# A change to a kernel

A Trainium2 kernel in raw Bass. Each change is traced through the code before it is run; then its result is given, and at the end why.

## The inputs

From the reference program:

~~~python
kernel_name = 'mk_lm_tower_d1_tok_ids256_r4_664faf'
~~~

The reference program's inputs, by name, type and shape:

~~~text
x: int32 [2, 2048]
L0_tok_emb_2: float32 [125000, 64]
L0_tok_emb_3: float32 [125000, 64]
L0_tok_emb_4: float32 [125000, 64]
L0_attn_Wk1: float32 [64, 64]
L0_attn_bk1: float32 [64]
L0_attn_Wk2: float32 [64, 64]
L0_attn_bk2: float32 [64]
L0_attn_Wq1: float32 [64, 64]
L0_attn_bq1: float32 [64]
L0_attn_Wq2: float32 [64, 64]
L0_attn_bq2: float32 [64]
L0_attn_Wv: float32 [64, 64]
L0_attn_bv: float32 [64]
L0_attn_ln_w: float32 [64]
L0_attn_ln_b: float32 [64]
L0_attn_Wo: float32 [64, 64]
L0_attn_bo: float32 [64]
L0_ffn_w1s: float32 [255, 64]
L0_ffn_b1s: float32 [255]
L0_ffn_w2s: float32 [255, 64, 64]
L0_ffn_b2s: float32 [255, 64]
~~~

## The kernel

This version passes the check below. Parts that the changes do not touch are left out, as marked.

~~~python
from contextlib import ExitStack
import concourse.bass as bass
from concourse import mybir
F32 = mybir.dt.float32
BF16 = mybir.dt.bfloat16
I32 = mybir.dt.int32
ALU = mybir.AluOpType
ACT = mybir.ActivationFunctionType
AXX = mybir.AxisListType.X
P = 128
B, T, D = 2, 2048, 64
K = 64
VOCAB = 125000
PRIME = 31
EPS = 1e-5
NT = B * T // P
TB = T // P
GT = 4
HP = GT // 2
NG = NT // GT
GN = GT * P
HN = HP * P
PAR = 64
NW = 9
GW = 32
MEAN, DEV, TOKEN = D, D + 1, D + 2
PW = D + 4
CH = 8
NQ = PAR // 4
NB = 3
OVP = 32
SLOTS = PAR * NT * P
OV0 = PAR * P
FAR = 1 << 16
BEYOND = 1 << 20
LOOP = 13
TWO_PI = 6.283185
ROUND = 12582912.0
W01, W23, W45, W7, W6 = 0, 2, 10, 42, 106
NBLK = 170
COLUMNS = [("ID", P), ("MASK", P), ("IOTA", P), ("FREQ", 1), ("OFF", 1), ("ROUND", 1), ("EPS", NG // B * 3 * GT), ("W1", P), ("W2", P),
# ... lines 42 to 44 left out
C = {}
C_ALL = 0
# ... lines 47 to 49 left out
def states(n):
    return n - n // TB
class Chain:
    def __init__(self, eng, sem):
        self.eng, self.sem, self.n = eng, sem, 0
    def put(self, ins):
        self.n += 1
        ins.then_inc(self.sem, 1)
    def settle(self):
        self.eng.wait_ge(self.sem, self.n)
def build(nc, x, emb2, emb3, emb4, small, nodes, paths, out):
    with ExitStack() as ctx:
        def sb(name, shape, dt=F32):
            return ctx.enter_context(nc.sbuf_tensor(name, shape, dt))
        def psum(name, shape):
            return ctx.enter_context(nc.psum_tensor(name, shape, F32))
        def sem(name):
            return ctx.enter_context(nc.semaphore(name))
        def sems(names):
            return [sem(n) for n in names.split()]
# ... lines 70 to 76 left out
        def const(name, rows=P, n=None):
            return cw[0:rows, C[name]:C[name] + (n or dict(COLUMNS)[name])]
        ident, mask, iota = const("ID"), const("MASK"), const("IOTA")
        tri64 = sb("tri64", [P, P], BF16)
        ones64 = sb("ones64", [P, P], BF16)
        onesb = sb("onesb", [P, P], BF16)
        iotab = sb("iotab", [1, GT, PAR], BF16)
        sel = sb("sel", [P, 5, P], BF16)
        claw = sb("claw", [P, P], BF16)
        w1d = sb("w1d", [P, P])
        lnwo = sb("lnwo", [D, D])
        lnb64 = sb("lnb64", [D, P])
        wvt = sb("wvt", [D, P])
        hcat = sb("hcat", [D, P])
        wpd = sb("wpd", [P, 2 * P])
        wqd = sb("wqd", [P, P])
        xi = sb("xi", [NT, 3 + P], I32)
        xf = sb("xf", [NT, 3 + P])
        hs = sb("hs", [NT, 3, P])
        hq = sb("hq", [NT, 3, P])
        idx = sb("idx", [P, 3, NT], I32)
        emb = sb("emb", [P, NT, 3, D])
        tsum = sb("tsum", [P, 2, GT, D])
        bn = sb("bn", [P, 3 * GT, 6])
        mv = sb("mv", [P, 3 * GT, 2])
        rv, ry, ra, rb = (sb(n, [P, 3 * GT]) for n in ("rv", "ry", "ra", "rb"))
        ri = sb("ri", [P, 3 * GT], I32)
        nbias = sb("nbias", [P, GT])
        xp = sb("xp", [P, 2, GT, D])
        h2 = sb("h2", [P, NT, D])
        xT = sb("xT", [P, 2, HN])
        hid = sb("hid", [P, GN])
        scratch = sb("scratch", [P, 5 * 2 * GN])
        ph, pu, pr = (scratch[:, n * 2 * GN:(n + 1) * 2 * GN].rearrange("p (a s) -> p a s", a=2) for n in range(3))
        pn = ph
        feat = sb("feat", [P, 2, 2, GN])
        kft = sb("kft", [P, GT, P])
        pt = sb("pt", [P, GT, P])
        st = sb("st", [P, 2 * GT, D])
        yT = sb("yT", [P, HN])
        xfin = sb("xfin", [P, GT, D])
        fT = sb("fT", [P, HN])
        bits = sb("bits", [P, HN], BF16)
        pay = sb("pay", [P, NT, PW])
        one = sb("one", [P, NT, PAR], BF16)
        lsum = sb("lsum", [P, PAR], BF16)
        lpart = sb("lpart", [P, PAR], BF16)
        rtmp = sb("rtmp", [P, GT, PAR])
        row0 = sb("row0", [P, GT])
        idx1 = sb("idx1", [P, NT], I32)
        wf = sb("wf", [P, NBLK, D])
        path = sb("path", [D + 1, PAR, GW])
        xs = emb[:].rearrange("p t j d -> p (t j d)")[:, 0:PAR * PW].rearrange("p (a w) -> p a w", w=PW)
        xov = sb("xov", [P, OVP, PW])
        xo4 = sb("xo4", [P, 4, PW])
        xq = sb("xq", [P, 4, 2, D])
        gq = sb("gq", [P, 4, GW], BF16)
# ... lines 134 to 159 left out
        slots = nc.dram_tensor("slots", (SLOTS, PW), F32, kind="Internal").ap()
        s_ids, s_ident, s_small, s_wf, s_slot0, s_path, s_xs = sems("s_ids s_ident s_small s_wf s_slot0 s_path s_xs")
        g_clear, dv = sems("g_clear dv")
        d_hash, p_hash, d_idx, d_fold, p_fold, d_wvt, p_wp, d_ready = sems("d_hash p_hash d_idx d_fold p_fold d_wvt p_wp d_ready")
        g_emb = [sem(f"g_emb{g}") for g in range(NG)]
        g_scat = [sem(f"g_scat{g}") for g in range(NG)]
        d_ln1, d_phase, d_mask, d_state, d_keep, d_h2, d_xf = sems("d_ln1 d_phase d_mask d_state d_keep d_h2 d_xf")
        d_bits, d_one, d_rank, d_slot, d_count = sems("d_bits d_one d_rank d_slot d_count")
        p_xT, p_q, p_hid, p_sc, p_phk, p_phq, p_inc, p_y, p_wp2 = sems("p_xT p_q p_hid p_sc p_phk p_phq p_inc p_y p_wp2")
        p_kft, p_hT, p_node, p_mis, p_rank = sems("p_kft p_hT p_node p_mis p_rank")
        a_xp, a_xT, a_hid, a_tk, a_tq, a_turn, a_sin, a_kft, a_yT, a_fT, a_pay = sems(
            "a_xp a_xT a_hid a_tk a_tq a_turn a_sin a_kft a_yT a_fT a_pay")
        p_cnt, d_ovc, p_ovi, d_cmp, p_pg, d_pg, d_ovx = sems("p_cnt d_ovc p_ovi d_cmp p_pg d_pg d_ovx")
        g_ovq, g_load, g_xov, d_roi = sems("g_ovq g_load g_xov d_roi")
# ... lines 174 to 177 left out
        def bc_mid(ap, shape):
            return ap.unsqueeze(1).to_broadcast(shape)
        def tile(t):
            return slice(t * P, (t + 1) * P)
        def tiles(g):
            return slice(g * GT, (g + 1) * GT)
        def half(h):
            return slice(h * D, (h + 1) * D)
        ids = x.rearrange("b t -> (b t)")
        xps, qps = xq0[:, 0:HN], xq0[:, HN:2 * HN]
        hps, nodeps = hs0[:, 0:HN], hs0[:, HN:2 * HN]
        yps, incps = yp[:, 0, 0:HN], yp[:, 0, HN:2 * HN].rearrange("p (t d) -> p t d", t=GT)
        wps = yp[:, 1].rearrange("p (t w) -> p t w", t=GT)
        misps, rankps = mr[:, 0:GT * PAR], mr[:, GT * PAR:2 * GT * PAR]
# ... lines 192 to 201 left out
        def _(sp):
# ... lines 203 to 215 left out
            for n in range(4):
                b0, b1 = n * quarter, min(NBLK, (n + 1) * quarter)
                sp.wait_ge(g_emb[n + 2], 16 * 3 * GT)
                sp.dma_start(wf[:, b0:b1, :].rearrange("p b d -> p (b d)"), nodes[:, b0 * D:b1 * D]).then_inc(s_wf, 16)
# ... lines 220 to 233 left out
            def gather(g):
                for t in range(g * GT, (g + 1) * GT):
                    for j, table in enumerate((emb2, emb3, emb4)):
                        pool.indirect_dma_start(emb[:, t, j, :], None, table,
                                                bass.IndirectOffsetOnAxis(idx[:, j, t:t + 1], 0)).then_inc(g_emb[g], 16)
            def scatter(g):
                pool.wait_ge(d_slot, g + 1)
                pool.wait_ge(a_pay, g + 1)
                for t in range(g * GT, (g + 1) * GT):
                    pool.indirect_dma_start(slots, bass.IndirectOffsetOnAxis(idx1[:, t:t + 1], 0), pay[:, t, :], None,
                                            bounds_check=SLOTS - 1, oob_is_err=False).then_inc(g_scat[g], 16)
# ... lines 245 to 257 left out
                pool.tensor_copy(ovq[:], ovx[:, bass.ds(j * 4, 4)]).then_inc(g_ovq, 1)
                pool.wait_ge(g_ovq, j + 1)
                pool.sem_inc(g_step, 1)
                for n in range(4):
                    pool.indirect_dma_start(xo4[:, n, :].bitcast(I32), None, slots.bitcast(I32), bass.IndirectOffsetOnAxis(ovq[:, n:n + 1], 0),
                                            bounds_check=SLOTS - 1, oob_is_err=False).then_inc(g_load, 16)
                pool.wait_ge(g_load, j * 64 + 64)
                pool.tensor_copy(xov[:, bass.ds(j * 4, 4), :], xo4[:]).then_inc(g_xov, 1)
                pool.wait_ge(g_xov, j + 1)
            for n in range(PAR):
                if n % 4 == 0:
                    pool.wait_ge(d_y, n // 4 + 1)
                pool.indirect_dma_start(rows_out, bass.IndirectOffsetOnAxis(roi[:, n:n + 1], 0), ys[:, n, :], None,
                                        bounds_check=B * T - 1, oob_is_err=False).then_inc(g_out, 16)
            with pool.Fori(0, nq) as j:
                pool.wait_ge(d_yov, j + 1)
                pool.sem_inc(g_step, 1)
                for n in range(4):
                    pool.indirect_dma_start(rows_out, bass.IndirectOffsetOnAxis(io4[:, n:n + 1], 0), yo4[:, n, :], None,
                                            bounds_check=B * T - 1, oob_is_err=False).then_inc(g_ov, 16)
                pool.wait_ge(g_ov, j * 64 + 64)
                pool.sem_inc(g_turn, 1)
            pool.wait_ge(g_out, 16 * PAR)
        @block.scalar
        def _(act):
            act.wait_ge(s_small, 16)
            def centre(g):
                act.wait_ge(d_ln1, g + 1)
                if g >= 2:
                    act.wait_ge(p_y, g - 1)
                for t in range(GT):
                    ins = act.activation(xp[:, g % 2, t, :], tsum[:, g % 2, t, :], ACT.Identity, bias=nbias[:, t:t + 1], scale=ry[:, t:t + 1])
                ins.then_inc(a_xp, 1)
            def turn_x(g):
                act.wait_ge(p_xT, g + 1)
                act.copy(xT[:, g % 2, :], xps).then_inc(a_xT, 1)
            def hidden(g):
                act.wait_ge(p_hid, g + 1)
                act.activation(hid[:].rearrange("q (a h s) -> q h a s", h=2, s=P), mm[:, :, 0:HN].rearrange("q h (a s) -> q h a s", s=P),
                               ACT.Gelu, bias=const("B1")).then_inc(a_hid, 1)
            def phases(g):
                act.wait_ge(p_phk, g + 1)
                act.activation(ph[:, 0, :], mm[:, 1, :], ACT.Tanh, bias=const("B2K")).then_inc(a_tk, 1)
                act.wait_ge(p_phq, g + 1)
                act.activation(ph[:, 1, :], mm[:, 0, :], ACT.Tanh, bias=const("B2Q")).then_inc(a_tq, 1)
                act.wait_ge(a_tk, g + 1)
                act.wait_ge(a_tq, g + 1)
                act.activation(pu[:], ph[:], ACT.Identity, bias=const("OFF"), scale=const("FREQ")).then_inc(a_turn, 1)
                act.wait_ge(a_turn, 2 * g + 1)
                act.activation(pn[:], pu[:], ACT.Identity, bias=const("ROUND")).then_inc(a_turn, 1)
            def features(g):
                act.wait_ge(d_phase, g + 1)
                if g >= 2:
                    act.wait_ge(p_y, g - 1)
                act.activation(feat[:, g % 2], pr[:], ACT.Sin, scale=-TWO_PI).then_inc(a_sin, 1)
            def turn_k(g):
                act.wait_ge(p_kft, g + 1)
                if g:
                    act.wait_ge(p_inc, g)
                act.copy(kft[:], mm[:, 1, :].rearrange("p (t f) -> p t f", t=GT)).then_inc(a_kft, 1)
            def turn_y(g):
                act.wait_ge(p_y, g + 1)
                if g:
                    act.wait_ge(p_wp2, g)
                act.copy(yT[:], yps).then_inc(a_yT, 1)
            def turn_f(g):
                act.wait_ge(p_hT, g + 1)
                if g:
                    act.wait_ge(p_node, g)
                act.copy(fT[:], hps).then_inc(a_fT, 1)
                act.wait_ge(d_xf, g + 1)
                act.wait_ge(g_clear, 2)
                act.copy(pay[:, tiles(g), 0:D], xfin[:]).then_inc(a_pay, 1)
            for k in range(NG + 4):
                if 0 <= k - 1 < NG:
                    features(k - 1)
                    turn_k(k - 1)
                if k < NG:
                    centre(k)
                    turn_x(k)
                    hidden(k)
                if 0 <= k - 3 < NG:
                    turn_f(k - 3)
                if 0 <= k - 1 < NG:
                    turn_y(k - 1)
                if k < NG:
                    phases(k)
            def turn_pages(q):
                act.wait_ge(p_x, q + 1)
                if q >= NB:
                    act.wait_ge(d_z, 4 * (q - NB + 1))
                    act.wait_ge(p_lg, q - NB + 1)
                xT4 = tp[0:D, :].rearrange("p (a b) -> p a b", a=4)
                act.copy(xb[0:D, q % NB], xT4)
                act.copy(x1[0:D, q % NB], xT4)
                act.copy(x1[D:P, q % NB], xT4).then_inc(a_x, 1)
            def gates(q):
                act.wait_ge(p_lg, q + 1)
                if q:
                    act.wait_ge(d_g, q)
                act.copy(s6[:], lgps[:, P:2 * P])
                act.activation(la[:], lgps[:, 0:P], ACT.Abs).then_inc(a_lg, 1)
                act.wait_ge(a_lg, q + 1)
                act.activation(ge[:], la[:], ACT.Gelu).then_inc(a_act, 1)
            def split(q):
                act.wait_ge(d_g, q + 1)
                act.copy(g16[:], g32[:]).then_inc(a_g16, 1)
            def split_rest(q):
                act.wait_ge(d_gr, q + 1)
                if q:
                    act.wait_ge(d_gT, q)
                act.copy(gr16[:], gr32[:]).then_inc(a_gr16, 1)
            def results(q):
                act.wait_ge(p_mm, q + 1)
                if q:
                    act.wait_ge(p_y2, q)
                act.copy(yTs[:], zps).then_inc(a_y, 1)
# ... lines 375 to 401 left out
        def _(pe):
            pe.wait_ge(s_ident, 16)
            pe.wait_ge(d_hash, 1)
            for j in range(3):
                last = pe.transpose(xq0[:, j * NT:(j + 1) * NT], hs[:, j, :], ident[0:NT, 0:NT])
            last.then_inc(p_hash, 1)
            pe.wait_ge(s_small, 16)
# ... lines 409 to 412 left out
            pe.wait_ge(d_fold, 1)
            pe.matmul(mm[:, 1, 0:D], hh, ident[0:D, 0:D], start=True, stop=False)
            pe.matmul(mm[:, 1, 0:D], lnb64[:], const("WO", D), start=False, stop=False)
            pe.matmul(mm[:, 1, 0:D], const("MEANROW", 1), const("BO", 1), start=False, stop=True)
# ... lines 417 to 419 left out
            def scores(g):
                pe.wait_ge(a_sin, g + 1)
                pe.wait_ge(a_tk, g + 1)
                for t in range(GT):
                    last = pe.transpose(mm[:, 1, tile(t)], feat[:, g % 2, 0, tile(t)], ident)
                last.then_inc(p_kft, 1)
                if g:
                    pe.wait_ge(d_mask, g)
                for t in range(GT):
                    last = pe.matmul(sc[:, t, :], feat[:, g % 2, 0, tile(t)], feat[:, g % 2, 1, tile(t)], start=True, stop=True)
                last.then_inc(p_sc, 1)
            def ranks(g):
                pe.wait_ge(d_one, g + 1)
                if g:
                    pe.wait_ge(d_rank, g)
                    pe.wait_ge(d_count, g)
                own = one[:, tiles(g), :].rearrange("p t c -> p (t c)")
                pe.matmul(rankps, tri64[:], own, start=True, stop=False)
                for u in range(GT - 1):
                    pe.matmul(rankps[:, (u + 1) * PAR:], ones64[:], bc_mid(one[:, g * GT + u, :], [P, GT - 1 - u, PAR]), start=False, stop=False)
                if g:
                    pe.matmul(rankps, ones64[:], bc_mid(lsum[:], [P, GT, PAR]), start=False, stop=False)
                pe.matmul(rankps, onesb[0:1, :], iotab[:].rearrange("p t c -> p (t c)"), start=False, stop=True).then_inc(p_rank, 1)
            def turn_x(g):
                pe.wait_ge(a_xp, g + 1)
                if g:
                    pe.wait_ge(a_xT, g)
                    pe.wait_ge(d_keep, g)
                for p in range(HP):
                    last = pe.transpose(xps[:, tile(p)], xp[:, g % 2, 2 * p:2 * p + 2, :].rearrange("q t d -> q (t d)"), ident)
                last.then_inc(p_xT, 1)
            def increments(g):
                pe.wait_ge(a_kft, g + 1)
                if g:
                    pe.wait_ge(a_yT, g)
                    pe.wait_ge(d_state, states(g * GT))
                for t in range(GT):
                    if (g * GT + t + 1) % TB:
                        last = pe.matmul(incps[:, t, :], kft[:, t, :], xp[:, g % 2, t, :], start=True, stop=True)
                last.then_inc(p_inc, 1)
            def base_hidden(g):
                pe.wait_ge(a_xT, g + 1)
                if g == 0:
                    pe.wait_ge(d_ready, 1)
                for p in range(HP):
                    last = pe.matmul(qps[:, tile(p)], xT[:, g % 2, tile(p)], wqd[:], start=True, stop=True)
                last.then_inc(p_q, 1)
                if g:
                    pe.wait_ge(a_kft, g)
                    pe.wait_ge(a_tq, g)
                for h in range(2):
                    last = pe.matmul(mm[:, h, 0:HN], w1d[half(h), :], xT[half(h), g % 2, :], start=True, stop=True)
                last.then_inc(p_hid, 1)
            def turn_h(g):
                pe.wait_ge(d_xf, g + 1)
                if g:
                    pe.wait_ge(a_fT, g)
                    pe.wait_ge(d_bits, g)
                for p in range(HP):
                    last = pe.transpose(hps[:, tile(p)], xfin[:, 2 * p:2 * p + 2, :].rearrange("q t d -> q (t d)"), ident)
                last.then_inc(p_hT, 1)
            def attend(g):
                pe.wait_ge(d_mask, g + 1)
                pe.wait_ge(d_state, states((g + 1) * GT))
                for p in range(HP):
                    pair = [(h, 2 * p + h, g * GT + 2 * p + h) for h in range(2)]
                    for h, t, n in pair:
                        last = pe.matmul(yps[half(h), tile(p)], xp[:, g % 2, t, :], pt[:, t, :], start=True, stop=(n % TB == 0))
                    for h, t, n in pair:
                        if n % TB:
                            last = pe.matmul(yps[half(h), tile(p)], st[:, n % (2 * GT), :], feat[:, g % 2, 1, tile(t)], start=False, stop=True)
                last.then_inc(p_y, 1)
            def phases(g):
                pe.wait_ge(a_hid, g + 1)
                pe.matmul(mm[:, 1, :], const("W2", D), hid[0:D, :], start=True, stop=True).then_inc(p_phk, 1)
                pe.matmul(mm[:, 0, :], cw[D:P, C["W2"]:C["W2"] + P], hid[D:P, :], start=True, stop=True).then_inc(p_phq, 1)
            def node_scores(g):
                pe.wait_ge(a_fT, g + 1)
                pe.matmul(nodeps, const("TREE"), fT[:], start=True, stop=True).then_inc(p_node, 1)
            def project(g):
                pe.wait_ge(a_yT, g + 1)
                if g:
                    pe.wait_ge(d_h2, g)
                for p in range(HP):
                    last = pe.matmul(yp[:, 1, p * 2 * P:(p + 1) * 2 * P], yT[:, tile(p)], wpd[:], start=True, stop=True)
                last.then_inc(p_wp2, 1)
            def classes(g):
                pe.wait_ge(d_bits, g + 1)
                if g:
                    pe.wait_ge(d_rank, g)
                for p in range(HP):
                    last = pe.matmul(misps[:, tile(p)], bits[:, tile(p)], claw[:], start=True, stop=True)
                last.then_inc(p_mis, 1)
            def keep_busy(count):
                for _ in range(count):
                    pe.matmul(mm[:, 0, :], tri64[:], sel[:, 0:4, :].rearrange("p c s -> p (c s)"), start=True, stop=True)
            for k in range(NG + 5):
                if 0 <= k - 1 < NG:
                    scores(k - 1)
                if 0 <= k - 4 < NG:
                    ranks(k - 4)
                if k < NG:
                    turn_x(k)
                if 0 <= k - 1 < NG:
                    increments(k - 1)
                if k < NG:
                    base_hidden(k)
                if 0 <= k - 3 < NG:
                    turn_h(k - 3)
                if 0 <= k - 1 < NG:
                    attend(k - 1)
                if k < NG:
                    phases(k)
                if 0 <= k - 3 < NG:
                    node_scores(k - 3)
                if 0 <= k - 1 < NG:
                    project(k - 1)
                if 0 <= k - 3 < NG:
                    classes(k - 3)
            keep_busy(8)
            pe.wait_ge(d_count, NG)
            pe.matmul(sc[0:PAR, 1, 0:1], lsum[:], onesb[:, 0:1], start=True, stop=True).then_inc(p_cnt, 1)
            keep_busy(3)
            pe.wait_ge(d_ovc, 1)
            pe.matmul(sc[0:PAR, 1, 1:2], cw[0:PAR, C["MASK"]:C["MASK"] + PAR], oce[:], start=True, stop=True).then_inc(p_ovi, 1)
            keep_busy(6)
            pe.wait_ge(d_cmp, 1)
            pe.matmul(sc[0:1, 3, OVP:OVP + 1], onesf[0:PAR, 0:1], oce[:], start=True, stop=True)
            pe.matmul(sc[0:1, 3, 0:OVP], cw[0:PAR, C["TOKEN"]:C["TOKEN"] + 1], page1[:], start=True, stop=True)
            pe.matmul(sc[:, 2, 0:OVP], ub[:], page1[:], start=True, stop=True)
            pe.matmul(sc[:, 2, OVP:2 * OVP], vb[:], page1[:], start=True, stop=True).then_inc(p_pg, 1)
            identb = onesb[:]
            def turn_pages(q):
                if q:
                    pe.wait_ge(a_x, q)
                pe.wait_ge(s_xs, 16 * (4 * q // CH + 1))
                for n in range(4):
                    last = pe.transpose(tp[0:D, tile(n)], xs[:, 4 * q + n, 0:D], ident)
                last.then_inc(p_x, 1)
            def node_logits(q):
# ... lines 560 to 571 left out
            def spread(n):
                pe.wait_ge(d_gT, n // 4 + 1)
                if n > 1:
                    pe.wait_ge(d_z, n - 1)
                u = slice(n % 4 * GW, (n % 4 + 1) * GW)
                for c in range(5):
                    last = pe.matmul(gps[n % 2][:, tile(c)], sel[u, c, :], gT[u, n // 4 % NB, :], start=True, stop=True)
                last.then_inc(p_g, 1)
            def node_products(q, part):
# ... lines 581 to 587 left out
                for n in ((0, 1), (2, 3, 6, 7), (4, 5, 8, 9), (10, 11, 12, 13))[part]:
# ... lines 589 to 591 left out
                    dst = slice((page - 2 * h) * P, (page - 2 * h + count) * P)
                    last = pe.matmul(zps[half(h), dst], wf[0:rows, blk, :], z[0:rows, c, src], start=(c == 0), stop=(n >= 12))
                if part == 3:
                    last.then_inc(p_mm, 1)
            def turn_back(q):
                pe.wait_ge(a_y, q + 1)
                if q:
                    pe.wait_ge(d_y, q)
                for j in range(2):
                    last = pe.transpose(backps[:, j].rearrange("p h d -> p (h d)"), yTs[:, tile(j)], ident)
                last.then_inc(p_y2, 1)
            keep_busy(16)
# ... lines 604 to 630 left out
            with pe.Fori(0, nq) as j:
                pe.wait_ge(d_loop, j * LOOP + 2)
                for n in range(4):
                    last = pe.transpose(tp[:, tile(n)], xq[:, n].rearrange("p a d -> p (a d)"), ident)
                last.then_inc(p_ov, 1)
                pe.wait_ge(a_ov, j + 1)
# ... lines 637 to 644 left out
                def spread4(n):
                    pe.wait_ge(d_z, j * 4 + (PAR + n - 1))
                    u = slice(n * GW, (n + 1) * GW)
                    for c in range(5):
                        last = pe.matmul(gps[n % 2][:, tile(c)], sel[u, c, :], gT[u, 0, :], start=True, stop=True)
                    last.then_inc(p_g, 1)
                spread4(0)
                for n in range(4):
# ... lines 653 to 656 left out
                    for c, blk in enumerate([(par >> 5) + W01, (par >> 3) + W23, (par >> 1) + W45, par + W7, par + W6]):
                        rows = P if c < 4 else D + NW
                        last = pe.matmul(zps4[:, n, :], zT[0:rows, 0, c, tile(n)],
                                         wf[0:rows, bass.ds(blk, 1), :].rearrange("p a d -> p (a d)"),
                                         start=(c == 0), stop=(c == 4))
                last.then_inc(p_mm, 1)
        @block.vector
        def _(dve):
# ... lines 665 to 706 left out
            put(dve.tensor_copy(hcat[:, 0:D], const("HH", D, D)))
            put(dve.tensor_tensor(rtmp[:].rearrange("p a b -> p (a b)")[:, 0:P], mask, ident, ALU.subtract))
            put(dve.tensor_copy(iotab[:], bc_mid(iota[0:1, 0:PAR], [1, GT, PAR])))
            put(dve.tensor_copy(sel[:].rearrange("p a b -> p (a b)"), const("SEL")))
            put(dve.tensor_copy(claw[:], const("CLASS")))
            settle()
            put(dve.tensor_scalar(tri64[:], rtmp[:].rearrange("p a b -> p (a b)")[:, 0:P], float(PAR), None, ALU.mult))
            dve.wait_ge(p_fold, 1)
            put(dve.tensor_copy(hcat[:, D:P], sc[0:D, 1, 0:D]))
            put(dve.tensor_copy(wvt[:, 0:D], sc[0:D, 0, 0:D]))
            put(dve.tensor_copy(wvt[:, D:P], sc[0:D, 0, 0:D]))
            settle()
            dve.tensor_copy(w1d[:], mm[:, 0, 0:P]).then_inc(d_wvt, 1)
            put(dve.tensor_copy(wqd[0:D, 0:D], mm[0:D, 1, 0:D]))
            put(dve.tensor_copy(wqd[D:P, D:P], mm[D:P, 1, 0:D]))
            dve.wait_ge(p_wp, 1)
            put(dve.tensor_copy(wpd[0:D, 0:P], yp[0:D, 1, 0:P]))
            put(dve.tensor_copy(wpd[D:P, P:2 * P], yp[D:P, 1, 0:P]))
            dve.wait_ge(g_clear, 2)
            put(dve.tensor_copy(pay[:, :, TOKEN], const("TOKEN")))
            settle()
            dve.wait_ge(d_wvt, 1)
            dve.sem_inc(d_ready, 1)
            def embed(g):
                t0, par = g * GT, g % 2
                dve.wait_ge(g_emb[g], 16 * 3 * GT)
                if g >= 2:
                    dve.wait_ge(a_xp, g - 1)
                if t0 % TB == 0:
                    for j in range(3):
                        put(dve.memset(emb[0:j + 1, t0, j, :], 0.0))
                    settle()
                put(dve.tensor_tensor(tsum[:, par], emb[:, t0:t0 + GT, 0, :], emb[:, t0:t0 + GT, 1, :], ALU.add))
                settle()
                put(dve.tensor_tensor(tsum[:, par], tsum[:, par], emb[:, t0:t0 + GT, 2, :], ALU.add))
            def reduce_phase(g):
                dve.wait_ge(a_turn, 2 * g + 2)
                if g:
                    dve.wait_ge(a_sin, g)
                dve.scalar_tensor_tensor(out=pr[:], in0=pn[:], scalar=-ROUND, in1=pu[:], op0=ALU.add,
                                         op1=ALU.subtract).then_inc(d_phase, 1)
            def place(g):
                t0 = g * GT
                dve.wait_ge(p_rank, g + 1)
                dve.wait_ge(d_one, g + 1)
                dve.tensor_tensor(rtmp[:], rankps.rearrange("p (t w) -> p t w", t=GT), one[:, tiles(g), :], ALU.mult).then_inc(d_rank, 1)
                put(dve.tensor_tensor(lpart[:], one[:, t0, :], one[:, t0 + 1, :], ALU.add))
                dve.wait_ge(d_rank, g + 1)
                put(dve.tensor_reduce(row0[:], rtmp[:], AXX, ALU.add))
                settle()
                put(dve.tensor_tensor(lpart[:], lpart[:], one[:, t0 + 2, :], ALU.add))
                dve.tensor_copy(idx1[:, tiles(g)], row0[:]).then_inc(d_slot, 1)
                settle()
                put(dve.tensor_tensor(lpart[:], lpart[:], one[:, t0 + 3, :], ALU.add))
                settle()
                dve.tensor_tensor(lsum[:], lsum[:], lpart[:], ALU.add).then_inc(d_count, 1)
            def layernorms(a, r, f):
                jobs = []
                if 0 <= a < NG:
                    jobs.append((0, tsum[:, a % 2]))
                if 0 <= f < NG:
                    jobs.append((2, h2[:, tiles(f), :]))
                if 0 <= r < NG:
                    jobs.append((1, wps[:, :, 0:D]))
                settle()
                for n, src in jobs:
                    if n == 1:
                        dve.wait_ge(p_wp2, r + 1)
                    if n == 2:
                        dve.wait_ge(d_h2, f + 1)
                    for t in range(GT):
                        put(dve.bn_stats(bn[:, n * GT + t, :], src[:, t, :]))
                settle()
                for n, _ in jobs:
                    for t in range(n * GT, (n + 1) * GT):
                        put(dve.bn_aggr(mv[:, t, :], bn[:, t, :]))
                settle()
                c0, c1 = min(n for n, *_ in jobs) * GT, (max(n for n, *_ in jobs) + 1) * GT
                e0 = C["EPS"] + (r % (TB // GT) if 0 <= r < NG else 0) * 3 * GT
                v, y, a2, b2, i2 = (q[:, c0:c1] for q in (rv, ry, ra, rb, ri))
                put(dve.tensor_tensor(v, mv[:, c0:c1, 1], cw[:, e0 + c0:e0 + c1], ALU.add))
                settle()
                if a >= 1:
                    dve.wait_ge(a_xp, min(a, NG))
                put(dve.tensor_single_scalar(i2, v.bitcast(I32), 1, op=ALU.logical_shift_right))
                settle()
                put(dve.tensor_scalar(y.bitcast(I32), i2, -1.0, float(0x5F3759DF), ALU.mult, ALU.add))
                settle()
                for _ in range(3):
                    put(dve.tensor_tensor(a2, y, y, ALU.mult))
                    settle()
                    put(dve.scalar_tensor_tensor(out=b2, in0=a2, scalar=-0.5, in1=v, op0=ALU.mult, op1=ALU.mult))
                    settle()
                    put(dve.scalar_tensor_tensor(out=y, in0=b2, scalar=1.5, in1=y, op0=ALU.add, op1=ALU.mult))
                    settle()
                if 0 <= a < NG:
                    put(dve.tensor_tensor(ra[:, 0:GT], mv[:, 0:GT, 0], ry[:, 0:GT], ALU.mult))
                    settle()
                    dve.tensor_scalar(nbias[:], ra[:, 0:GT], -1.0, 1.0, ALU.mult, ALU.add).then_inc(d_ln1, 1)
                if 0 <= f < NG:
                    c = 2 * GT
                    if f:
                        dve.wait_ge(p_hT, f)
                        dve.wait_ge(a_pay, f)
                    put(dve.tensor_copy(pay[:, tiles(f), MEAN], mv[:, c:c + GT, 0]))
                    put(dve.tensor_tensor(pay[:, tiles(f), DEV], rv[:, c:c + GT], ry[:, c:c + GT], ALU.mult))
                    for t in range(GT):
                        ins = dve.tensor_scalar(xfin[:, t, :], h2[:, f * GT + t, :], mv[:, c + t, 0:1], ry[:, c + t:c + t + 1], ALU.subtract, ALU.mult)
                        if t < GT - 1:
                            put(ins)
                        else:
                            ins.then_inc(d_xf, 1)
                if 0 <= r < NG:
                    for t in range(GT):
                        n = r * GT + t
                        ins = dve.scalar_tensor_tensor(out=h2[:, n, :], in0=wps[:, t, D:P], scalar=ry[:, GT + t:GT + t + 1], in1=h2[:, n, :],
                                                       op0=ALU.mult, op1=ALU.add)
                        if t < GT - 1:
                            put(ins)
                        else:
                            ins.then_inc(d_h2, 1)
            def causal(g):
                dve.wait_ge(p_sc, g + 1)
                if g:
                    dve.wait_ge(p_y, g)
                dve.tensor_tensor(pt[:], sc[:], bc_mid(mask, [P, GT, P]), ALU.mult).then_inc(d_mask, 1)
            def keep(g):
                dve.wait_ge(p_q, g + 1)
                dve.scalar_tensor_tensor(out=h2[:, tiles(g), :], in0=tsum[:, g % 2], scalar=0.25, in1=qps.rearrange("p (t d) -> p t d", t=GT),
                                         op0=ALU.mult, op1=ALU.add).then_inc(d_keep, 1)
            def state(g):
                dve.wait_ge(p_inc, g + 1)
                for t in range(GT):
                    n = g * GT + t
                    if (n + 1) % TB == 0:
                        continue
                    new, old = st[:, (n + 1) % (2 * GT), :], st[:, n % (2 * GT), :]
                    if n % TB == 0:
                        ins = dve.tensor_copy(new, incps[:, t, :])
                    else:
                        dve.wait_ge(d_state, states(n))
                        ins = dve.tensor_tensor(new, incps[:, t, :], old, ALU.add)
                    ins.then_inc(d_state, 1)
            def choices(g):
                dve.wait_ge(p_node, g + 1)
                if g:
                    dve.wait_ge(p_mis, g)
                dve.tensor_scalar(bits[:], nodeps, const("BNODE"), 0.0, ALU.add, ALU.is_gt).then_inc(d_bits, 1)
            def member(g):
                dve.wait_ge(p_mis, g + 1)
                dve.tensor_single_scalar(one[:, tiles(g), :].rearrange("p t c -> p (t c)"), misps, 0.0, op=ALU.is_equal).then_inc(d_one, 1)
            embed(0)
            for k in range(NG + 5):
                if 0 <= k - 1 < NG:
                    reduce_phase(k - 1)
                if k - 3 < NG:
                    layernorms(k, k - 2, k - 3)
                if 0 <= k - 4 < NG:
                    place(k - 4)
                if 0 <= k - 1 < NG:
                    causal(k - 1)
                if k < NG:
                    keep(k)
                if 0 <= k - 1 < NG:
                    state(k - 1)
                if 0 <= k - 3 < NG:
                    choices(k - 3)
                if k + 1 < NG:
                    embed(k + 1)
                if 0 <= k - 3 < NG:
                    member(k - 3)
            dve.wait_ge(p_cnt, 1)
            put(dve.tensor_copy(onesb[:], ident))
            put(dve.tensor_copy(cnt[:], sc[0:PAR, 1, 0:1]))
            put(dve.tensor_scalar(oci[:], sc[0:PAR, 1, 0:1], float(P - 1), None, ALU.add))
            settle()
            put(dve.tensor_single_scalar(oci[:], oci[:], 7, op=ALU.logical_shift_right))
            settle()
            dve.tensor_scalar(oce[:], oci[:], -1.0, 0.0, ALU.add, ALU.max).then_inc(d_ovc, 1)
            dve.wait_ge(p_ovi, 1)
            put(dve.tensor_copy(occ[:], sc[0:PAR, 1, 1:2]))
            dve.wait_ge(d_ovc, 1)
            put(dve.tensor_tensor(exc[:], sc[0:PAR, 1, 1:2], oce[:], ALU.subtract))
            settle()
            put(dve.tensor_scalar(ge1[:], iota[0:PAR, 0:OVP], exc[:], None, ALU.is_ge))
            put(dve.scalar_tensor_tensor(out=cu[:], in0=exc[:], scalar=-float(OV0), in1=cw[0:PAR, C["TOKEN"]:C["TOKEN"] + 1],
                                         op0=ALU.mult, op1=ALU.add))
            put(dve.scalar_tensor_tensor(out=cv[:], in0=exc[:], scalar=float(P), in1=cnt[:], op0=ALU.mult, op1=ALU.add))
            settle()
            put(dve.scalar_tensor_tensor(out=page1[:], in0=iota[0:PAR, 0:OVP], scalar=occ[:], in1=ge1[:],
                                         op0=ALU.is_lt, op1=ALU.mult))
            put(dve.tensor_scalar(ub[:], iota[0:PAR, :], 0.0, cu[:], ALU.mult, ALU.add))
            put(dve.tensor_scalar(vb[:], iota[0:PAR, :], 0.0, cv[:], ALU.mult, ALU.add))
            settle()
            dve.memset(ovx[:], BEYOND).then_inc(d_cmp, 1)
            dve.wait_ge(p_pg, 1)
            dve.wait_ge(d_cmp, 1)
# ... lines 904 to 915 left out
            def products(n, b, page, xa, xc):
                z, w = zT[:, b, :, tile(page)], gps[n % 2][:, 0:5 * P].rearrange("p (c s) -> p c s", c=5)
                dve.tensor_tensor(z[:, 0:4, :], w[:, 0:4, :], bc_mid(xa, [P, 4, P]), ALU.mult)
                dve.tensor_tensor(z[:, 4, :], w[:, 4, :], xc, ALU.mult).then_inc(d_z, 1)
            def tokens(c):
                dve.wait_ge(s_xs, 16 * (c + 1))
                src = xs[:, c * CH:(c + 1) * CH, TOKEN]
                settle()
                put(dve.tensor_scalar(rot[:], src, 0.0, float(FAR + 1), ALU.is_equal, ALU.mult))
                settle()
                put(dve.scalar_tensor_tensor(out=roi[:, c * CH:(c + 1) * CH], in0=src, scalar=-1.0, in1=rot[:], op0=ALU.add, op1=ALU.add))
            def finish(q):
                dve.wait_ge(p_y2, q + 1)
                for t in range(4):
                    n = 4 * q + t
                    put(dve.scalar_tensor_tensor(out=ys[:, n, :], in0=xs[:, n, 0:D], scalar=xs[:, n, DEV:DEV + 1],
                                                 in1=backps[:, t % 2, t // 2, :], op0=ALU.mult, op1=ALU.add))
                settle()
                four = slice(4 * q, 4 * q + 4)
                dve.tensor_tensor(ys[:, four, :], ys[:, four, :], xs[:, four, MEAN:MEAN + 1].to_broadcast([P, 4, D]),
                                  ALU.add).then_inc(d_y, 1)
            def gates(q):
                dve.wait_ge(a_act, q + 1)
                put(dve.tensor_scalar(turn6[:], s6[:], 0.0, const("RIGHT"), ALU.is_gt, ALU.mult))
                settle()
                if q:
                    dve.wait_ge(a_g16, q)
                dve.scalar_tensor_tensor(out=g32[:], in0=turn6[:], scalar=const("REST"), in1=ge[:], op0=ALU.add,
                                         op1=ALU.mult).then_inc(d_g, 1)
            def gates_rest(q):
                dve.wait_ge(a_g16, q + 1)
                if q:
                    dve.wait_ge(a_gr16, q)
                dve.scalar_tensor_tensor(out=gr32[:], in0=g16[:], scalar=const("LATER1"), in1=g32[:], op0=ALU.mult,
                                         op1=ALU.add).then_inc(d_gr, 1)
            def gates_last(q):
                dve.wait_ge(a_gr16, q + 1)
                if q >= NB:
                    dve.wait_ge(p_g, 4 * (q - NB + 1))
                dve.scalar_tensor_tensor(out=gT[:, q % NB, :], in0=gr16[:], scalar=const("LATER2"), in1=gr32[:], op0=ALU.mult,
                                         op1=ALU.add).then_inc(d_gT, 1)
# ... lines 957 to 981 left out
            with dve.Fori(0, nq) as j:
                dve.wait_ge(g_xov, j + 1)
                page = xov[:, bass.ds(j * 4, 4), :]
                step = lambda ins: ins.then_inc(d_loop, 1)
                for h in range(2):
                    step(dve.tensor_copy(xq[:, :, h, :], page[:, :, 0:D]))
# ... lines 988 to 1016 left out
                for n in range(4):
                    ins = dve.scalar_tensor_tensor(out=yo4[:, n, :], in0=xq[:, n, 0, :], scalar=mq[:, n, DEV - MEAN:DEV - MEAN + 1],
                                                   in1=zps4[:, n, :], op0=ALU.mult, op1=ALU.add)
                step(ins)
                dve.wait_ge(d_loop, j * LOOP + LOOP)
                dve.tensor_tensor(yo4[:], yo4[:], mq[:, :, 0:1].to_broadcast([P, 4, D]), ALU.add).then_inc(d_yov, 1)
                dve.wait_ge(d_yov, j + 1)
def lay_out_small(np, w):
# ... lines 1025 to 1031 left out
    a[:, C["OFF"]] = np.where(r < K, 0.25, 0.0)
    eps = np.empty((P, TB // GT, 3, GT), np.float32)
    eps[:, :, 0], eps[:, :, 2] = 16 * EPS, EPS
    eps[:, :, 1] = EPS * K * (1 + r[:, None, None] + P * np.arange(TB).reshape(TB // GT, GT))
    a[:, C["EPS"]:C["EPS"] + 3 * TB] = eps.reshape(P, 3 * TB)
    sel = a[:, C["SEL"]:C["SEL"] + 5 * P].reshape(P, 5, P)
    for row in range(P):
# ... lines 1039 to 1050 left out
    a[:, C["TOKEN"]:C["TOKEN"] + NT] = 1 + r[:, None] + P * np.arange(NT)
    centre = np.eye(D) - 1.0 / D
    c = np.arange(PAR)
    for n in range(2):
        half = slice(n * D, (n + 1) * D)
        a[:D, C["HH"] + n * D:C["HH"] + (n + 1) * D] = centre
        a[half, C["TREE"] + n * D:C["TREE"] + n * D + PAR - 1] = w["w1s"][:PAR - 1].T
        a[half, C["BNODE"]][:PAR - 1] = w["b1s"][:PAR - 1]
        a[n * D + PAR - 1, C["BNODE"]] = 1.0
        miss = a[half, C["CLASS"] + n * D:C["CLASS"] + (n + 1) * D]
        for level in range(6):
            right = (c >> (5 - level)) & 1
# ... lines 1063 to 1091 left out
def lay_out_paths(np, w1s, b1s):
    a = np.zeros((D + 1, PAR, GW), np.float32)
    p = np.arange(PAR)
    nodes = [(1 << level) - 1 + (p >> (6 - level)) for level in range(6)] + [127 + 2 * p, 128 + 2 * p, 63 + p]
    for part in range(3):
        for n, node in enumerate(nodes):
            a[:D, :, part * NW + n] = w1s[node].T
            a[D, :, part * NW + n] = b1s[node]
    return a.reshape(D + 1, PAR * GW)
def kernel(**inputs):
# ... lines 1102 to 1113 left out
    args = [nc.dram_tensor(n, a.shape, mybir.dt.from_np(a.dtype), kind="ExternalInput").ap() for n, a in arrays.items()]
    out = nc.dram_tensor("out", (B, T, D), F32, kind="ExternalOutput").ap()
# ... lines 1116 to 1118 left out
~~~

## The check

Each version is built for the chip and then run in the instruction-level simulator with its race detector on. The run must end, and the outputs must be finite and agree with the reference within bounds. A version can fail by a data race, a semaphore race, a deadlock, NaN or inf, wrong values, a read of memory that it has not written, or a refusal by the build. The simulator fills memory that was never written with NaN and refuses most reads of bytes that still belong to an earlier tile.

## Change 1, to the kernel above

~~~diff
--- before.py
+++ after.py
@@ -102,7 +102,7 @@
         rv, ry, ra, rb = (sb(n, [P, 3 * GT]) for n in ("rv", "ry", "ra", "rb"))
         ri = sb("ri", [P, 3 * GT], I32)
         nbias = sb("nbias", [P, GT])
-        xp = sb("xp", [P, 2, GT, D])
+        xp = sb("xp", [P, 3, GT, D])
         h2 = sb("h2", [P, NT, D])
         xT = sb("xT", [P, 2, HN])
         hid = sb("hid", [P, GN])
@@ -283,10 +283,10 @@
             act.wait_ge(s_small, 16)
             def centre(g):
                 act.wait_ge(d_ln1, g + 1)
-                if g >= 2:
-                    act.wait_ge(p_y, g - 1)
+                if g >= 3:
+                    act.wait_ge(p_y, g - 2)
                 for t in range(GT):
-                    ins = act.activation(xp[:, g % 2, t, :], tsum[:, g % 2, t, :], ACT.Identity, bias=nbias[:, t:t + 1], scale=ry[:, t:t + 1])
+                    ins = act.activation(xp[:, g % 3, t, :], tsum[:, g % 2, t, :], ACT.Identity, bias=nbias[:, t:t + 1], scale=ry[:, t:t + 1])
                 ins.then_inc(a_xp, 1)
             def turn_x(g):
                 act.wait_ge(p_xT, g + 1)
@@ -328,14 +328,17 @@
                 act.wait_ge(d_xf, g + 1)
                 act.wait_ge(g_clear, 2)
                 act.copy(pay[:, tiles(g), 0:D], xfin[:]).then_inc(a_pay, 1)
+            centre(0)
             for k in range(NG + 4):
+                if k < NG:
+                    turn_x(k)
                 if 0 <= k - 1 < NG:
                     features(k - 1)
                     turn_k(k - 1)
                 if k < NG:
-                    centre(k)
-                    turn_x(k)
                     hidden(k)
+                if k + 1 < NG:
+                    centre(k + 1)
                 if 0 <= k - 3 < NG:
                     turn_f(k - 3)
                 if 0 <= k - 1 < NG:
@@ -446,7 +449,7 @@
                     pe.wait_ge(a_xT, g)
                     pe.wait_ge(d_keep, g)
                 for p in range(HP):
-                    last = pe.transpose(xps[:, tile(p)], xp[:, g % 2, 2 * p:2 * p + 2, :].rearrange("q t d -> q (t d)"), ident)
+                    last = pe.transpose(xps[:, tile(p)], xp[:, g % 3, 2 * p:2 * p + 2, :].rearrange("q t d -> q (t d)"), ident)
                 last.then_inc(p_xT, 1)
             def increments(g):
                 pe.wait_ge(a_kft, g + 1)
@@ -455,7 +458,7 @@
                     pe.wait_ge(d_state, states(g * GT))
                 for t in range(GT):
                     if (g * GT + t + 1) % TB:
-                        last = pe.matmul(incps[:, t, :], kft[:, t, :], xp[:, g % 2, t, :], start=True, stop=True)
+                        last = pe.matmul(incps[:, t, :], kft[:, t, :], xp[:, g % 3, t, :], start=True, stop=True)
                 last.then_inc(p_inc, 1)
             def base_hidden(g):
                 pe.wait_ge(a_xT, g + 1)
@@ -484,7 +487,7 @@
                 for p in range(HP):
                     pair = [(h, 2 * p + h, g * GT + 2 * p + h) for h in range(2)]
                     for h, t, n in pair:
-                        last = pe.matmul(yps[half(h), tile(p)], xp[:, g % 2, t, :], pt[:, t, :], start=True, stop=(n % TB == 0))
+                        last = pe.matmul(yps[half(h), tile(p)], xp[:, g % 3, t, :], pt[:, t, :], start=True, stop=(n % TB == 0))
                     for h, t, n in pair:
                         if n % TB:
                             last = pe.matmul(yps[half(h), tile(p)], st[:, n % (2 * GT), :], feat[:, g % 2, 1, tile(t)], start=False, stop=True)
@@ -514,12 +517,12 @@
                 for _ in range(count):
                     pe.matmul(mm[:, 0, :], tri64[:], sel[:, 0:4, :].rearrange("p c s -> p (c s)"), start=True, stop=True)
             for k in range(NG + 5):
+                if k < NG:
+                    turn_x(k)
+                if 0 <= k - 4 < NG:
+                    ranks(k - 4)
                 if 0 <= k - 1 < NG:
                     scores(k - 1)
-                if 0 <= k - 4 < NG:
-                    ranks(k - 4)
-                if k < NG:
-                    turn_x(k)
                 if 0 <= k - 1 < NG:
                     increments(k - 1)
                 if k < NG:
@@ -732,6 +735,7 @@
                 dve.wait_ge(g_emb[g], 16 * 3 * GT)
                 if g >= 2:
                     dve.wait_ge(a_xp, g - 1)
+                    dve.wait_ge(d_keep, g - 1)
                 if t0 % TB == 0:
                     for j in range(3):
                         put(dve.memset(emb[0:j + 1, t0, j, :], 0.0))
@@ -786,8 +790,8 @@
                 v, y, a2, b2, i2 = (q[:, c0:c1] for q in (rv, ry, ra, rb, ri))
                 put(dve.tensor_tensor(v, mv[:, c0:c1, 1], cw[:, e0 + c0:e0 + c1], ALU.add))
                 settle()
-                if a >= 1:
-                    dve.wait_ge(a_xp, min(a, NG))
+                if 1 <= a <= NG:
+                    dve.wait_ge(a_xp, a)
                 put(dve.tensor_single_scalar(i2, v.bitcast(I32), 1, op=ALU.logical_shift_right))
                 settle()
                 put(dve.tensor_scalar(y.bitcast(I32), i2, -1.0, float(0x5F3759DF), ALU.mult, ALU.add))
@@ -856,11 +860,13 @@
                 dve.wait_ge(p_mis, g + 1)
                 dve.tensor_single_scalar(one[:, tiles(g), :].rearrange("p t c -> p (t c)"), misps, 0.0, op=ALU.is_equal).then_inc(d_one, 1)
             embed(0)
+            layernorms(0, -1, -1)
+            embed(1)
             for k in range(NG + 5):
                 if 0 <= k - 1 < NG:
                     reduce_phase(k - 1)
                 if k - 3 < NG:
-                    layernorms(k, k - 2, k - 3)
+                    layernorms(k + 1, k - 2, k - 3)
                 if 0 <= k - 4 < NG:
                     place(k - 4)
                 if 0 <= k - 1 < NG:
@@ -871,8 +877,8 @@
                     state(k - 1)
                 if 0 <= k - 3 < NG:
                     choices(k - 3)
-                if k + 1 < NG:
-                    embed(k + 1)
+                if k + 2 < NG:
+                    embed(k + 2)
                 if 0 <= k - 3 < NG:
                     member(k - 3)
             dve.wait_ge(p_cnt, 1)
~~~

### Trace

1. The hunks in order.
- `xp` goes from 2 to 3 slots, adding 4·64·4 = 1024 bytes per partition.
- ACT `centre`: writes `xp[g % 3]`; its wait becomes `p_y >= g - 2` from g = 3.
- ACT loop: `centre(0)` goes before the loop, then `turn_x(k)`, `features`/`turn_k(k-1)`, `hidden(k)`, `centre(k+1)`.
- PE `turn_x`, `increments`, `attend`: read `xp[g % 3]`.
- PE loop: `turn_x(k)`, `ranks(k-4)`, `scores(k-1)`.
- DVE `embed`: adds a wait `d_keep >= g - 1`.
- DVE `layernorms`: the wait on `a_xp` applies only for 1 <= a <= NG.
- DVE loop: prologue `embed(0)`, `layernorms(0,-1,-1)`, `embed(1)`; body `layernorms(k+1, k-2, k-3)` and `embed(k+2)`.

Constants: NT = 32, NG = 8, TB = 16.

2. Does the third `xp` slot have its readers protected? `centre(3)` writes slot 0, last used by group 0. The readers of group 0 are PE `turn_x(0)`, `increments(0)` and `attend(0)`. `last.then_inc(p_y, 1)` in `attend(0)` makes `p_y` 1, and `centre(3)` waits for 3-2 = 1. The Trainium skill's TensorE page says matmuls start and complete in program order, so `p_y` covers the earlier readers too. For g = 7 the wait is 5, which is `attend(4)`, and 7 % 3 = 4 % 3 = 1. Every printed reader and the writer use `% 3`. For g = 0, 1, 2 the slots are fresh. This closes.

3. `tsum` keeps two slots while `embed` runs one group further ahead. `embed(2)` writes slot 0 at k = 0. Group 0's readers are the `bn_stats` of `layernorms(0)`, settled in the prologue; `centre(0)`, covered by `a_xp >= 1`; and `keep(0)`, covered by the new `d_keep >= 1`. `keep(0)` precedes `embed(2)` on the queue, so the wait can be met. Middle trip k = 4: `embed(6)` waits `a_xp >= 5` (`centre(4)`) and `d_keep >= 5` (`keep(4)`). Last trip k = 5: `embed(7)` waits 6 and 6. `keep(k)` reads slot k % 2, while `embed(k+1)` filled the other one. The slots hold.

4. `nbias` and `ry[:, 0:GT]` have one slot. `layernorms(1)` at k = 0 waits `a_xp >= 1`, so `centre(0)` has read them before `y` is rewritten; `nbias` follows. At k = 4, a = 5 waits `a_xp >= 5`, which is `centre(4)`, issued by ACT at k = 3. For a = 8 the wait is 8, `centre(7)`, issued by ACT at k = 6. For a = 9 to 11 there is no group 0 job, so c0 is 4 or 8 and `ry[:, 0:4]` is untouched. Before the wait only `bn`, `mv` and `rv` are written, and ACT reads none of them.

5. Are the job ranges whole? k = 0 gives (1,-2,-3): job 0. k = 2 gives (3,0,-1): columns 0 to 8. k = 3 gives (4,1,0): 0 to 12. k = 7 gives (8,5,4): 4 to 12. k = 10 gives (11,8,7): only job 2, 8 to 12. No empty list reaches `min`. The `e0` shift depends on r alone, and `lay_out_small` shows rows 0 and 2 of `eps` constant over groups. The prologue call uses e0 = C["EPS"]. No unwritten `mv` column is used.

6. Start-up deadlock? DVE finishes `layernorms(0)`, making `d_ln1` 1; ACT `centre(0)` makes `a_xp` 1; PE `turn_x(0)` makes `p_xT` 1; ACT `turn_x(0)` makes `a_xT` 1; PE `base_hidden(0)` makes `p_q` and `p_hid` 1. DVE passes `layernorms(1)` on `a_xp` 1, then `keep(0)` on `p_q` 1, then `embed(2)`. ACT does `hidden(0)`, `centre(1)` on `d_ln1` 2, and `phases(0)` on PE `phases(0)`. At k = 1 PE `turn_x(1)` needs `a_xp` 2, `a_xT` 1 and `d_keep` 1, all present.

7. Middle trip k = 4. PE `turn_x(4)` needs `centre(4)` (ACT k = 3), `a_xT` 4 and `keep(3)` (DVE k = 3). `ranks(0)` needs `d_one` 1 from `member(0)`, the end of DVE k = 3, which needs only `classes(0)` of PE k = 3 and `embed(5)` with `a_xp` 4, `d_keep` 4. ACT `turn_x(4)` gets `p_xT` 5, then `features(3)` gets `d_phase` 4 from DVE's first call at k = 4. PE `scores(3)` gets `a_sin` 4. DVE `layernorms(5,2,1)` needs `a_xp` 5, `p_wp2` 3 from PE k = 3, `d_h2` 2, `p_hT` 1 and `a_pay` 1, all from trip 3. ACT `centre(5)` needs `d_ln1` 6 and `p_y` 3, `attend(2)` of PE k = 3. DVE `place(0)` needs `ranks(0)`, which PE issues before `scores(3)`. `causal(3)` then needs `p_sc` 4. Each wait points to an earlier call; no cycle appears.

8. Last trips. ACT `centre(7)` is issued at k = 6, and `k + 1 < NG` stops there; 8 increments of `a_xp` result. PE `turn_x(7)` wants 8. At k = 8 PE starts with `ranks(4)`, then `scores(7)`. DVE at k = 8 has no `keep`, and `layernorms(9,6,5)` skips the `a_xp` wait. Counts match.

9. Do PSUM banks stay separated after the reorder? `xq0` holds `xps` and `qps`: `turn_x(k)` waits `a_xT >= k` and `d_keep >= k`, so both engines have left it; `base_hidden(k)` waits `a_xT >= k+1` before writing `qps`. Bank `mm[:, 1]`: `scores(k-1)` waits `a_tk >= k`, and `base_hidden(k)` waits `a_kft` and `a_tq >= k`. Bank `mr`: `ranks` waits `d_one`, `d_rank` and `d_count`; `classes(g)` waits `d_rank >= g`. These closures do not need the old call order.

10. Buffers that leaned on the weakened `centre` wait? `xT[k % 2]` is rewritten by ACT after `hidden(k-2)` saw `p_hid` k-1, the end of its PE readers. `feat` has its own wait `p_y >= g - 1`. `kft` waits `p_inc`, `yT` waits `p_wp2`. `hid` follows `p_phq` in the previous `phases`. `ph`/`pu` are rewritten in `phases(k)` after `features(k-1)` saw `d_phase` k. `st` has 8 slots: `state(g)` writes m = 4g+4 over m = 4g-4, read by `attend(g-1)`, and `causal(g)` waits `p_y >= g` just before. All close by their own lines.

11. Is `h2` visible to `layernorms` r = k-2? `keep(k-2)` is ordered through `turn_x(k-1)` (`d_keep >= k-1`) ahead of `project(k-2)` and `p_wp2`. For r = 7 there is no `turn_x(8)`; `keep(7)` is followed by many DVE operations and settles in trips 7 to 9. VectorE's queue is strict FIFO by the Trainium skill's tensor engine page, and the skill's VectorE page describes the stale read between consecutive operations, removed by one intervening operation. Here many intervene.

12. `embed(1)` and later reads of `emb` come earlier, each behind `g_emb[g]` with 16·3·4 = 192. `emb` has a region per tile, so gathers reuse nothing. The Pool order of `gather` calls is left out, as are the allocations that would complete the SBUF sum; growth is only 1 KiB.

13. The printed lines yield no fault. The riskiest new access is `embed(k+2)` overwriting the `tsum` slot that `keep(k)` reads, closed by `dve.wait_ge(d_keep, g - 1)`; next is `centre(k+1)` into `xp`, closed by `act.wait_ge(p_y, g - 2)`. What remains is the left-out space total and Pool order. The forecast is a pass.

Verdict before the run: it passes the check (chance of passing: 88 in 100).

### Result

The version passed the check. It also gave the right result on a Trainium2 chip.

## Why change 1 passed

A near version failed with a data race:

~~~text
RaceCondition: Single-core race (core 0)
WRITE(tsum) without proper synchronization with prior op READ(tsum) which is DVE instruction #89, but this WRITE is only synchronized with DVE instructions through #87.
Prior Instruction I-3538 : DVE TensorScalarPtr wait:S[p_q]>=1 out=[dt.float32@h2_set:[[2048, 128], [1, 256]]] in=[dt.float32@tsum_set:[[512, 128], [1, 256]], 0.25, dt.float32@xq0_set+256:[[512, 128], [1, 256]]] op0=AluOpType.mult reverse0=False op1=AluOpType.add reverse1=False apply_transpose=False is_tensor_scalar_addr=False is_scalar_tensor_tensor=True is_tensor_tensor_scan=False negate_second_output=False  update:S[d_keep]++1
[cut]
~~~

From that version to this one:

~~~diff
--- before.py
+++ after.py
@@ -736,4 +736,5 @@
                 if g >= 2:
                     dve.wait_ge(a_xp, g - 1)
+                    dve.wait_ge(d_keep, g - 1)
                 if t0 % TB == 0:
                     for j in range(3):
~~~

The easiest place to break is `tsum`, which keeps two slots while `embed` now runs one group further ahead. In trip k, `keep(k)` reads `tsum[:, g % 2]`. Soon after, on the same Vector queue, `embed(k + 2)` writes that same slot. In trip 0 nothing lies between them: `state`, `choices` and the memset are all skipped. The kernel before the change called `embed(k + 1)` there, which overwrote the slot read by `keep(k - 1)`; the `settle()` calls of trip k's `layernorms` had come between.

`dve.wait_ge(d_keep, g - 1)` closes the gap. For `embed(2)` it asks for 1, which `keep(0)` posts; for `embed(7)` it asks for 6, which `keep(5)` posts.

The near version lacks only this line. Its message names a WRITE(tsum) against READ(tsum) by DVE instruction #89, I-3538, which waits `p_q` >= 1 and increments `d_keep`: this is `keep(0)`. The write is synchronized only through #87. It is likely the first add of `embed(2)`, since the message does not print the writer. The `a_xp` wait covers the Scalar engine's read, not the read by `keep(0)`. The deciding rule comes from the message: a later write by a Vector instruction needs proven completion of an earlier Vector instruction's read, not queue order alone.

The trace in hindsight. The forecast was right. Step 3 decided it: it paired `keep(0)` with `embed(2)` on slot 0, named the added `d_keep >= 1`, and recounted correctly to 6 for `embed(7)`. Step 11 argues `keep(7)` partly from queue order and intervening operations; the later `settle()` calls support it, and the pass agrees. Step 12 rests on left-out lines for the Pool gather order and the remaining allocations; the pass settles the space doubt and shows no hang or race in this build. The deadlock doubts of steps 6 to 8 are settled too. The separate chip result shows correct output for this version; no chip run of the near version is shown.

To carry over. When a prefetch into a two-slot buffer moves one group earlier on the same engine, recount which reader last used the slot now overwritten, and check that a wait or an explicit drain covers that reader's own completion, not only the readers on other engines.
